# A change to a kernel

A Trainium2 kernel in raw Bass. Each change is traced through the code before it is run; then its result is given, and at the end why.

## The inputs

From the reference program:

~~~python
kernel_name = 'mk_recurrent_d2_jaxref_r8_1112e0'
~~~

The reference program's inputs, by name, type and shape:

~~~text
L0_attn_x: float32 [16, 256, 128]
L0_attn_W_qkv: float32 [384, 128]
L0_attn_W_out: float32 [128, 128]
L0_attn_b_out: float32 [128]
L0_ffn_gate_w: float32 [128, 8]
L0_ffn_w1: float32 [8, 128, 64]
L0_ffn_b1: float32 [8, 64]
L0_ffn_w2: float32 [8, 64, 128]
L0_ffn_b2: float32 [8, 128]
L1_attn_theta_K: float32 [128, 128]
L1_attn_theta_V: float32 [128, 128]
L1_attn_theta_Q: float32 [128, 128]
L1_attn_W0: float32 [128, 128]
L1_attn_b0: float32 [128]
L1_ffn_Wg: float32 [128, 8]
L1_ffn_W1: float32 [8, 128, 512]
L1_ffn_b1: float32 [8, 512]
L1_ffn_W2: float32 [8, 512, 128]
L1_ffn_b2: float32 [8, 128]
~~~

## The kernel

This version passes the check below. Parts that the changes do not touch are left out, as marked.

~~~python
from contextlib import ExitStack
import concourse.bass as bass
from concourse import mybir
F32 = mybir.dt.float32
BF16 = mybir.dt.bfloat16
I32 = mybir.dt.int32
U32 = mybir.dt.uint32
ALU = mybir.AluOpType
ACT = mybir.ActivationFunctionType
AX = mybir.AxisListType
P = 128
LN_EPS = 1e-5
ATT_EPS = 1e-6
NORM_EPS = 1e-9
LR = 0.01
RSQRT_SEED = 0x5F3759DF
EXP_FLOOR = -87.0
HUGE = float(1 << 60)
TILES = 4
LEVELS = 7
BASE = 16
FIRST = BASE.bit_length() - 1
BLOCKS = P // BASE
DIAG = BASE * (BASE + 1)
TILE_ROOM = BLOCKS * BASE * (P + 1)
NEWTON = 3
HALVES = 2
UNIT = HALVES * P
RING = 4
ROW = P + 2
COL_ID, COL_W = P, P + 1
CHOICES = 2
ENDS = ((0, 1), (1, 3), (3, 5), (5, 7), (7, 8))
ENDS_PE = (3, 4)
STORES = (0, 1, 2, 5, 6, 3, 4, 7)
YBUFS = 4
SLOT = P // TILES
PARTS = 3
XBUFS = 5
HALF = P // 2
GATES_LAG = 2
FIRST_IDLE = 12
IDLE = 2
WIDE = (0, 1, 6, 7)
FIRST_X = 2
ROOTS_TO = {0: 1, 1: 3, 3: 8}
ORDER = (
# ... lines 48 to 96 left out
def two_block_kernel(nc, x, W_qkv, W_out, b_out, gate_w, w1_0, b1_0, w2_0, b2_0,
                     theta_K, theta_V, theta_Q, W0, b0, Wg, W1, b1, W2, b2, out):
    seqs, seq_len, D = x.shape
    E = gate_w.shape[1]
    HID0 = E * w1_0.shape[2]
    F = W1.shape[2]
    assert D == P and seq_len == 2 * P
    n_tiles = seqs * seq_len // P
    groups = n_tiles // TILES
    J0 = HID0 // P
    JF = F // P
    HT = E * JF
    tokens = n_tiles * P
    REGION = tokens + UNIT
    MIN_UNITS = 3
    FIRST_UNITS = 1
    FIRST_ALL = FIRST_UNITS * E
    FILLINGS = 2 + RING
    GROUP_SENDS = 16 * CHOICES * TILES
    GW = TILES * P
    RATE = 2.0 * LR / D
    x_rows = x.rearrange("s (h p) d -> p (s h) d", p=P)
    out_rows = out.rearrange("s (h p) d -> p (s h) d", p=P)
    routed = nc.dram_tensor("routed", (E * REGION, ROW), F32, kind="Internal").ap()
    results = nc.dram_tensor("results", (CHOICES * tokens + (FILLINGS + YBUFS) * UNIT, D), F32, kind="Internal").ap()
    n_room = nc.dram_tensor("n_room", (TILES, TILE_ROOM), F32, kind="Internal").ap()
    inv_room = nc.dram_tensor("inv_room", (2, TILES, TILE_ROOM), F32, kind="Internal").ap()
    def whole_rows(room):
        return room[..., 0:P * P]
    def diagonal_blocks(room):
        return (room.rearrange("t (b x) -> (t b) x", b=BLOCKS)[:, 0:BASE * P]
                .rearrange("n (r c) -> n r c", c=P)[:, :, 0:BASE])
    ctx = ExitStack()
    with ctx:
        def sb(name, shape, dt=F32):
            return ctx.enter_context(nc.sbuf_tensor(name, shape, dt))
        def banks(name):
            return ctx.enter_context(nc.psum_tensor(name, [P, 2, 512], F32))
        def sem(name):
            return ctx.enter_context(nc.semaphore(name))
        x_all = sb("x_all", [P, n_tiles, D])
        w1_all = sb("w1_all", [P, E, F])
# ... lines 139 to 160 left out
        ident = sb("ident", [P, P])
# ... lines 162 to 165 left out
        before = sb("before", [P, P], BF16)
        ones_b = sb("ones_b", [P, P], BF16)
        region0 = sb("region0", [P, E])
# ... lines 169 to 190 left out
        GT = 2 * TILES
# ... lines 192 to 212 left out
        filled = sb("filled", [P, E])
        send = [sb(f"send{i}", [P, CHOICES, TILES, ROW]) for i in range(2)]
        cnt_f = sb("cnt_f", [1, E])
        cnt_i = sb("cnt_i", [1, E], I32)
        units_i = sb("units_i", [1, E], I32)
        bound_f = sb("bound_f", [1, E + 1])
        table = sb("table", [1, 2 * E + 2], I32)
        kT = sb("kT", [P, GW])
        qT = sb("qT", [P, GW])
        nT = [sb(f"nT_{i}", [P, TILES, P]) for i in range(2)]
        qkT = [sb(f"qkT_{i}", [P, TILES, P]) for i in range(2)]
        crossT = [sb(f"crossT_{i}", [P, TILES, P]) for i in range(2)]
        inv = [sb(f"inv_{i}", [P, 2, TILES, P]) for i in range(2)]
        xinvT, xinv = ([m[:, k, :, :] for m in inv] for k in range(2))
# ... lines 227 to 240 left out
        y_to = sb("y_to", [P, YBUFS, HALVES], U32)
        spare = sb("spare", [P, YBUFS, HALVES], I32)
        silu_first = sb("silu_first", [P, 1])
        y_wt = sb("y_wt", [P, HALVES])
        def mix1(first, end):
            return w1_all[:, first:end, :].rearrange("p g (t d) -> p (g t) d", d=D)
        res_lower = [w1_all[:, g, :].rearrange("p (a d) -> p a d", d=D) for g in range(groups - 1)] + [nT[0][:, :, :]]
        res_higher = [w2_all[:, g * TILES:(g + 1) * TILES, :] for g in range(groups)]
        psA, psB, psC, psD = (banks(n) for n in ("psA", "psB", "psC", "psD"))
        def rank_bank(g):
            return (psC[:, 1, GW - (TILES + 1) * E:GW] if g == groups - 1 else psA[:, 1, P:P + (TILES + 1) * E])
        def sum_ps_of(g):
            return (psD, psA, psB, psC)[g // 2][:, g % 2, :]
        def tiles(ps, n=TILES):
            return ps.rearrange("p (t d) -> p t d", d=P)[:, 0:n, :]
        def pairs(ps):
            return ps[:, :, :].rearrange("p b (t d) -> p b t d", t=2)
        def by_pair(m):
            return m.rearrange("p (b t) d -> p b t d", b=2)
# ... lines 260 to 274 left out
        dve_order = sem("dve_order")
        apart = sem("apart")
        table_ready = sem("table_ready")
        fill_in = sem("fill_in")
        prefilled = sem("prefilled")
        inv_zeroed = sem("inv_zeroed")
        n_out = sem("n_out")
        n_base_in = sem("n_base_in")
        inv_out = sem("inv_out")
        inv_in = sem("inv_in")
        all_landed = sem("all_landed")
        lower_in = [sem(f"lower_in{g}") for g in range(groups)]
        res_in = [sem(f"res_in{g}") for g in range(groups)]
        S = {n: sem(n) for n in (
            "roots0_ready", "roots1_ready", "xn0_ready", "xt0_ps", "xt0_ready", "v0_ps", "v0_ready", "lg0_read", "k0_ps", "k0_ready", "q0_ps",
            "q0_ready", "d_ready", "th_ready", "tanh_ready", "sel0_ready", "selb_ready", "tok_ready", "weights_ready",
            "kv0_ps", "kv0_ready", "selT_ps", "selT_ready", "att_ps", "z0_ready", "s0_raw", "s0_ready",
            "hid0_ps", "hg0_ready", "y0_ps", "gg0_ready", "silu0_ready", "x1_ready", "xn1_ready",
# ... lines 293 to 307 left out
            "hid_ps",
            "gelu_ready",
            "h1_free",
            "yb_ready",
            "yw_ready",
            *(f"y_sent{i}" for i in range(YBUFS)),
            "out_ps",
            "y_landed",
            "sum_ps", "mix_ready", "silu1_ready", "x2_ready", "x3_ps", "x3_ready", "x_out",
        )}
        SEEDED = {"y_landed": YBUFS, "unit_in": 1, "ring_free": RING, "h1_free": JF,
                  "gelu_ready": JF, "yw_ready": HALVES}
        def wait_on(eng, name, value):
            eng.wait_ge(S[name], value + SEEDED.get(name, 0))
        def blocks(m, lv, odd):
            return m.rearrange("p t (n a b) -> p t n a b", a=2, b=1 << lv)[:, :, :, odd, :]
        def halves(ps, lv, odd, g):
            if g in WIDE:
                return blocks(tiles(ps), lv, odd)
            return packed(ps, lv)
        def packed(ps, lv):
            return ps[:, 0:TILES * HALF].rearrange("p (t n b) -> p t n b", t=TILES, b=1 << lv)
        assert J0 == 4 and BASE == 16 and LEVELS == 7 and E == 8
        def gate_tiles(p):
            first = 0 if p < groups else TILES
            return slice(first, GT if p >= GATES_LAG else TILES)
        def first_pass(eng, work, unit_work):
            for entry in ORDER:
                g, step = entry.split(" ", 1)
                if g == "U":
                    what, *k = step.split()
                    unit_work(what, *map(int, k))
                else:
                    work(step, int(g))
        def resid_banks(g):
            return psD if g < FIRST_X else psC if g == groups - 1 else psB
        MAX_UNITS = (CHOICES * tokens) // UNIT + MIN_UNITS * E
        def unit_bounds(eng, first=0, last=E + 1):
            eng.wait_ge(table_ready, 1)
            return [eng.value_load(table[0:1, e:e + 1], min_val=FIRST_ALL, max_val=MAX_UNITS)
                    for e in range(first, last)]
        def other_units(eng, bounds, hid, out, between=lambda: None):
            for e in range(E):
                hid(bounds[e], e)
                out(bounds[e] - 1, e - 1 if e else E - 1, e)
                with eng.Fori(bounds[e] + 1, bounds[e + 1]) as u:
                    hid(u, e)
                    out(u - 1, e, e)
            between()
            out(bounds[E] - 1, E - 1, None)
        block = ctx.enter_context(nc.Block())
        @block.sync
        def _(sp):
            sp.dma_start(x_all[:, 0:TILES, :], x_rows[:, 0:TILES, :]).then_inc(x_in[0], 16)
            for n, w in ((NAT_Q, W_qkv[0:D, :]), (NAT_K, W_qkv[D:2 * D, :]),
                         (NAT_V, W_qkv[2 * D:3 * D, :]), (NAT_OUT, W_out),
# ... lines 364 to 389 left out
            def load_unit(u, row):
                wait_on(sp, "unit_in", u * 16)
                sp.sem_inc(apart, 1)
                wait_on(sp, "ring_free", u - RING + 1)
                sp.dma_start(ring[:, bass.ds(u % RING, 1), :, :].rearrange("p r a d -> p (r a) d"),
                             routed[bass.ds(row, UNIT), :].rearrange("(a p) d -> p a d", p=P)
                             ).then_inc(S["unit_in"], 16)
            def work(step, g):
# ... lines 398 to 405 left out
                elif step == "diag":
# ... lines 407 to 417 left out
                    elif g == 3:
                        sp.dma_start(b2_all[:, :, :].rearrange("p e d -> p (e d)"),
                                     b2.rearrange("(a e) d -> a (e d)", a=1).broadcast_to([P, E * D])).then_inc(w_l1, 16)
                elif step == "base":
                    if g == 0:
# ... lines 423 to 438 left out
            def unit_work(what, k=0):
                if what == "fill":
                    sp.wait_ge(table_ready, 1)
                    for e in range(E):
                        free = sp.value_load(table[0:1, E + 1 + e:E + 2 + e], min_val=e * REGION,
                                             max_val=e * REGION + tokens)
                        sp.dma_start(routed[bass.ds(free, UNIT), :].rearrange("(a p) d -> p a d", p=P),
                                     fill[:, e % 2, :, :]).then_inc(fill_in, 16)
                elif what == "load":
                    if k == 0:
                        wait_on(sp, "rows_landed", groups - 1)
                        sp.sem_inc(apart, 1)
                    load_unit(k, k % E * REGION + k // E * UNIT)
# ... lines 452 to 456 left out
            for e in range(E):
                with sp.Fori(bounds[e], bounds[e + 1]) as u:
                    load_unit(u, nc.s_assert_within((u - bounds[e] + FIRST_UNITS) * UNIT + e * REGION,
                                                    e * REGION, e * REGION + tokens))
            wait_on(sp, "unit_in", bounds[E] * 16)
            sp.sem_inc(apart, 1)
            sp.sem_inc(S["unit_in"], 2 * 16)
            def load_results(c, to, signal):
                for g in range(groups):
                    at = c * tokens + g * GW
                    sp.dma_start(to[g], results[at:at + GW, :].rearrange("(p t) d -> p t d", t=TILES)
                                 ).then_inc(signal[g], 16)
            wait_on(sp, "y_landed", bounds[E - 1])
            load_results(0, res_lower, lower_in)
            sp.wait_ge(all_landed, 1)
            load_results(1, res_higher, res_in)
            by_dve = 0
            for g in STORES:
                if g in ENDS_PE:
                    sp.wait_ge(S["x3_ready"], ENDS_PE.index(g) + 1)
                else:
                    by_dve += 1
                    sp.wait_ge(S["x2_ready"], by_dve)
                sp.dma_start(out_rows[:, g * TILES:(g + 1) * TILES, :],
                             x_all[:, g * TILES:(g + 1) * TILES, :]).then_inc(S["x_out"], 16)
            sp.wait_ge(S["x_out"], 16 * groups)
        @block.gpsimd
        def _(pool):
            done = [0]
            def ordered(ins):
                ins.then_inc(pool_order, 1)
                done[0] += 1
                pool.wait_ge(pool_order, done[0])
# ... lines 490 to 556 left out
            pool.sem_inc(S["y_landed"], SEEDED["y_landed"])
            def work(step, g):
                par = g % 2
                def ready(*names):
                    for n in names:
                        wait_on(pool, n, g + 1)
                    pool.sem_inc(apart, 1)
# ... lines 564 to 570 left out
                elif step.startswith("send"):
# ... lines 572 to 578 left out
                    for c in range(CHOICES):
                        pool.indirect_dma_start(
                            routed[:, :], bass.IndirectOffsetOnAxis(ap=slot[par][:, c, t:t + 1], axis=0),
                            send[par][:, c, t, :], None).then_inc(S["rows_sent"], 16)
            def send_results(u, buf):
                for a in range(HALVES):
                    wait_on(pool, "yw_ready", u * HALVES + a + 1)
                    pool.sem_inc(apart, 1)
                    pool.indirect_dma_start(
                        results[:, :], bass.IndirectOffsetOnAxis(ap=y_to[:, buf, a:a + 1], axis=0),
                        yw[:, buf, a, :], None).then_inc(S[f"y_sent{buf}"], 16)
                if not (isinstance(u, int) and u == 0):
                    pool.wait_ge(S[f"y_sent{(buf - 1) % YBUFS}"], (u - buf + (YBUFS if buf else 0)) * (16 * HALVES // YBUFS))
                    pool.sem_inc(S["y_landed"], 1)
            def unit_work(what, k=0):
                if what == "sent":
                    pool.wait_ge(S["rows_sent"], groups * GROUP_SENDS)
                    pool.sem_inc(S["rows_landed"], 1)
                elif what == "out":
                    send_results(k, k % YBUFS)
# ... lines 599 to 602 left out
                                         max_val=MAX_UNITS + YBUFS - 1)
            assert FIRST_ALL % YBUFS == 0
            with pool.Fori(FIRST_ALL, rounds_end, YBUFS) as u:
                for buf in range(YBUFS):
                    send_results(u + buf if buf else u, buf)
            pool.wait_ge(S[f"y_sent{YBUFS - 1}"], rounds_end * (16 * HALVES // YBUFS))
            pool.sem_inc(all_landed, 1)
        def load_small(act):
            act.dma_start(b1_nat[0:HT, :], b1.rearrange("e (j p) -> (e j) p", p=P)).then_inc(w_nat, 16)
            act.dma_start(b1_nat[HT:HT + J0, :], b1_0.rearrange("e h -> (e h)")
                          .rearrange("(j p) -> j p", p=P)).then_inc(w_nat, 16)
            act.dma_start(wv_gate0[:, D:], gate_w).then_inc(w_gates, 16)
            act.dma_start(res_gate1[:, D:], Wg).then_inc(w_gates, 16)
        @block.tensor
        def _(pe):
            mm = nc.tensor.matmul
            tr = nc.tensor.transpose
            def idle_products(n, to=psC[:, 1, 0:P]):
                for _ in range(n):
                    mm(to, ident[:, :], ident[:, :], start=True, stop=True)
# ... lines 623 to 631 left out
            tr(psD[:, 1, 3 * P:3 * P + HT + J0], b1_nat[:, :],
               ident[0:HT + J0, 0:HT + J0]).then_inc(prep_ps, 1)
            pe.sem_inc(S["h1_free"], SEEDED["h1_free"])
            def col(t):
                return slice(t * P, (t + 1) * P)
            def work(step, g):
                def ready(name, per=1, k=1):
                    wait_on(pe, name, g * per + k)
# ... lines 640 to 643 left out
                elif step == "wv":
                    pe.wait_ge(prep_sb, 1)
                    mm(psB[:, 0, 0:P], nat[:, NAT_V, :], woutT, start=True, stop=True).then_inc(prep_ps, 1)
                elif step == "weights":
                    pe.wait_ge(prep_sb, 3)
                    mm(psC[:, 0, 0:P], nat[:, NAT_TQ, :], w0T, start=True, stop=True)
                    mm(psB[:, 1, 0:P], nat[:, NAT_TK, :], w0T, start=True, stop=True).then_inc(prep_ps, 1)
                elif step == "xt0":
                    ready("xn0_ready")
# ... lines 653 to 880 left out
            def turn(u):
                pe.wait_ge(S["xu_ready"], u + 1)
                for a in range(HALVES):
                    last = tr(psB[:, 0, col(a)], xu[:, a, :], ident[:, :])
                last.then_inc(S["xuT_ps"], 1)
            def hid(u, e):
                pe.wait_ge(S["xuT_ready"], u + 1)
                for j in range(JF):
                    if j % 2 == 0:
                        wait_on(pe, "gelu_ready", (u - 1) * JF + j + 2)
                    last = mm(psA[:, j // 2, (j % 2) * UNIT:(j % 2 + 1) * UNIT],
                              w1_all[:, e, j * P:(j + 1) * P], xuT[:, :], start=True, stop=True)
                    if j % 2:
                        last.then_inc(S["hid_ps"], 1)
                turn(u + 1)
            def out(u, f, e):
                wait_on(pe, "yw_ready", u * HALVES)
                if e is None:
                    for a in range(HALVES):
                        for k in range(JF):
                            if a == 0:
                                wait_on(pe, "gelu_ready", u * JF + k + 1)
                            last = mm(psC[:, a, 0:D], h1T[:, k, a * P:(a + 1) * P],
                                      w2_all[:, f * JF + k, :], start=(k == 0), stop=(k == JF - 1))
                            if a == HALVES - 1:
                                last.then_inc(S["h1_free"], 1)
                        if a == 0:
                            last.then_inc(S["out_ps"], 1)
                    return
                for k in range(JF):
                    wait_on(pe, "gelu_ready", u * JF + k + 1)
                    for a in range(HALVES):
                        last = mm(psC[:, a, 0:D], h1T[:, k, a * P:(a + 1) * P],
                                  w2_all[:, f * JF + k, :], start=(k == 0), stop=(k == JF - 1))
                        if a == 0 and k == JF - 1:
                            last.then_inc(S["out_ps"], 1)
                    last.then_inc(S["h1_free"], 1)
            def first_out(u):
                wait_on(pe, "yw_ready", u * HALVES)
                for a in range(HALVES):
                    for k in range(JF):
                        if a == 0:
                            wait_on(pe, "gelu_ready", u * JF + k + 1)
                        last = mm(psB[:, 1, col(a)], h1T[:, k, a * P:(a + 1) * P],
                                  w2_all[:, u % E * JF + k, :], start=(k == 0), stop=(k == JF - 1))
                        if a == HALVES - 1:
                            last.then_inc(S["h1_free"], 1)
                    if a == 0:
                        last.then_inc(S["out_ps"], 1)
            def unit_work(what, k=0):
                if what == "first":
                    pe.wait_ge(w_l1, 16 * 3)
                    wait_on(pe, "s0_raw", groups)
                    wait_on(pe, "gg0_ready", groups)
                    wait_on(pe, "res_ready", groups - 1)
                    wait_on(pe, "lg1_read", groups - 1)
                    wait_on(pe, "rank_read", groups - 1)
                    turn(0)
                elif what == "hid":
                    load_bounds(BOUNDS_BY[k])
                    hid(k, k % E)
                elif what == "out":
                    first_out(k)
            bounds = []
            BOUNDS_BY = [min(max(2 * (k - 3), 0) + (k == FIRST_ALL - 1), E + 1) for k in range(FIRST_ALL)]
            def load_bounds(upto):
                if len(bounds) < upto:
                    bounds.extend(unit_bounds(pe, len(bounds), upto))
            first_pass(pe, work, unit_work)
            def lower(g):
                pe.wait_ge(lower_in[g], 16)
                if g == 0:
                    wait_on(pe, "s1_ready", groups)
                elif g == 4:
                    pe.wait_ge(S["xuT_ready"], bounds[E] + 1)
                elif g == 6:
                    wait_on(pe, "yw_ready", bounds[E] * HALVES)
                mm(sum_ps_of(g), ident[:, :], res_lower[g], start=True, stop=False)
            other_units(pe, bounds, hid, out, lambda: lower(0))
            for g in range(1, groups):
                lower(g)
            for g in range(groups):
                pe.wait_ge(res_in[g], 16)
                mm(sum_ps_of(g), ident[:, :], res_higher[g], start=False, stop=True).then_inc(S["sum_ps"], 1)
            for n, g in enumerate(ENDS_PE):
                pe.wait_ge(S["silu1_ready"], n + 1)
                mm(sum_ps_of(n), ident[:, :], x_all[:, g * TILES:(g + 1) * TILES, :], start=True, stop=False)
            for n, g in enumerate(ENDS_PE):
                pe.wait_ge(S["mix_ready"], g + 1)
                mm(sum_ps_of(n), ident[:, :], w1_all[:, g, :], start=False, stop=True).then_inc(S["x3_ps"], 1)
        @block.scalar
        def _(act):
            load_small(act)
            f = nc.scalar.activation
            act.sem_inc(S["gelu_ready"], SEEDED["gelu_ready"])
            def normalise(to, g, rstd, shift, first, signal):
                for t in range(TILES):
                    last = f(to[:, t, 0:D], x_all[:, g * TILES + t, :], ACT.Identity,
                             scale=rstd[:, first + t:first + t + 1], bias=shift[:, first + t:first + t + 1])
                last.then_inc(S[signal], 1)
            def work(step, g):
                par = g % 2
                def ready(name, per=1, k=1):
                    wait_on(act, name, g * per + k)
                if step == "wout":
                    act.wait_ge(prep_ps, 1)
                    f(wT[:, 0:4, :], tiles(psD[:, 0, :]), ACT.Copy).then_inc(prep_sb, 1)
                elif step == "wv":
                    act.wait_ge(prep_ps, 3)
                    f(wv_gate0[:, 0:D], psB[:, 0, 0:P], ACT.Copy).then_inc(prep_sb, 1)
                elif step == "weights":
                    f(wT[:, 4:7, :], tiles(psD[:, 1, :], 3), ACT.Copy)
                    f(b1T[:, :], psD[:, 1, 3 * P:3 * P + HT + J0], ACT.Copy).then_inc(prep_sb, 1)
                    act.wait_ge(prep_ps, 4)
                    f(m_out[:, :], psC[:, 0, 0:P], ACT.Copy).then_inc(prep_sb, 1)
                elif step == "cb0":
                    act.wait_ge(w_small, 16 * 2)
                    f(cb0[:, :], bias_rows[:, 1, :], ACT.Copy, scale=RATE).then_inc(prep_sb, 1)
                elif step == "ln0":
                    wait_on(act, "roots0_ready", 1 + sum(n <= g for n in ROOTS_TO if n))
                    if g:
                        wait_on(act, "xt0_ps", g)
                    normalise(xn, g, rstd0, shift0, g * TILES, "xn0_ready")
                elif step == "norm1":
                    ready("roots1_ready")
                    if g >= 2:
                        wait_on(act, "rows_landed", g - 1)
                    normalise(send[par][:, 0], g, rstd1, shift1, 0, "xn1_ready")
                elif step == "xt0":
                    ready("xt0_ps")
                    f(xnT0[par][:, :], psA[:, 0, :], ACT.Copy).then_inc(S["xt0_ready"], 1)
                elif step == "v":
                    ready("v0_ps")
                    f(by_pair(v0[:, :, :])[:, :, :, 0:D], pairs(psA)[:, :, :, 0:D],
                      ACT.Copy).then_inc(S["v0_ready"], 1)
                elif step == "kv":
                    ready("kv0_ps")
# ... lines 1018 to 1071 left out
                elif step == f"join{LEVELS - 1}":
                    lv = LEVELS - 1
                    ready(f"join{lv}_ps")
                    f(xinvT[par][0:HALF, :, HALF:P],
                      psD[0:HALF, 1, 0:TILES * HALF].rearrange("p (t d) -> p t d", t=TILES),
                      ACT.Copy).then_inc(S[f"xinvT{lv}_ready"], 1)
                elif step.startswith("half"):
                    lv = int(step[4:])
                    ready(f"p{lv}_ps")
                    f(blocks(pn, lv, 0), halves(psD[:, 0, :], lv, 0, g),
                      ACT.Copy).then_inc(S[f"p{lv}_ready"], 1)
                elif step == "turn":
                    ready("xt_ps")
                    f(xinv[par][0:HALF, :, 0:HALF],
                      psD[0:HALF, 0, 0:TILES * HALF].rearrange("p (t d) -> p t d", t=TILES),
                      ACT.Copy).then_inc(S[f"xinv{LEVELS - 2}_ready"], 1)
                elif step == "u1":
                    ready("u1_ps")
                    f(upd[:, 0::2, :], tiles(psD[:, 0, :], 2), ACT.Copy).then_inc(S["u1_ready"], 1)
                elif step == "u2":
                    ready("u2_ps")
                    f(upd[:, 1::2, :], tiles(psD[:, 0, :], 2), ACT.Copy).then_inc(S["u2_ready"], 1)
            def turned(u):
                act.wait_ge(S["xuT_ps"], u + 1)
                f(xuT[:, :], psB[:, 0, 0:UNIT], ACT.Copy).then_inc(S["xuT_ready"], 1)
            def gelus(u, e):
                for j in range(JF):
                    n = e * JF + j
                    if j % 2 == 0:
                        act.wait_ge(S["hid_ps"], u * (JF // 2) + j // 2 + 1)
                    wait_on(act, "h1_free", (u - 1) * JF + j + 1)
                    f(h1T[:, j, :], psA[:, j // 2, (j % 2) * UNIT:(j % 2 + 1) * UNIT], ACT.Gelu,
                      bias=b1T[:, n:n + 1]).then_inc(S["gelu_ready"], 1)
            def out(u, f, e):
                if e is not None:
                    gelus(u + 1, e)
            def unit_work(what, k=0):
                if what == "first":
                    turned(0)
                elif what == "hid":
                    turned(k + 1)
                elif what == "gelu":
                    gelus(0, 0)
                elif what == "out":
                    gelus(k + 1, (k + 1) % E)
                    if k > FIRST_ALL // 2 - 1:
                        bounds.extend(unit_bounds(act, len(bounds), len(bounds) + (E + 1) // 3))
            bounds = []
            first_pass(act, work, unit_work)
            other_units(act, bounds, lambda u, e: turned(u + 1), out)
            f(silu_first[:, :], b1T[:, 0:1], ACT.Silu)
            for g in range(groups):
                act.wait_ge(S["sum_ps"], g + 1)
                f(w1_all[:, g, :], sum_ps_of(g), ACT.Silu).then_inc(S["silu1_ready"], 1)
            for n, g in enumerate(ENDS_PE):
                act.wait_ge(S["x3_ps"], n + 1)
                f(x_all[:, g * TILES:(g + 1) * TILES, :], tiles(sum_ps_of(n)), ACT.Copy).then_inc(S["x3_ready"], 1)
        @block.vector
        def _(dve):
            v = nc.vector
            counted = [0]
            def link(ins):
                ins.then_inc(dve_order, 1)
                counted[0] += 1
                dve.wait_ge(dve_order, counted[0])
            def wait_apart(value, *signals):
                for s in signals:
                    dve.wait_ge(S[s], value)
                dve.sem_inc(apart, 1)
            def weight_products():
                dve.wait_ge(prep_ps, 4)
                dve.wait_ge(prep_sb, 3)
                dve.sem_inc(apart, 1)
                v.tensor_tensor(res_gate1[:, 0:D], tvT, psB[:, 1, 0:P], ALU.subtract).then_inc(prep_dve, 1)
                dve.wait_ge(prep_dve, 1)
                v.tensor_scalar(res_gate1[:, 0:D], res_gate1[:, 0:D], RATE, None, ALU.mult).then_inc(prep_dve, 1)
                dve.sem_inc(S["ring_free"], SEEDED["ring_free"])
                dve.sem_inc(S["yw_ready"], SEEDED["yw_ready"])
                v.tensor_copy(filled[:, :], region0[:, :]).then_inc(prep_dve, 1)
                dve.wait_ge(prep_dve, 3)
            def split_b2():
# ... lines 1153 to 1170 left out
            def moments(stats, mv, first, n, x_first):
                for t in range(n):
                    last = v.bn_stats(stats[:, first + t, :], x_all[:, x_first + t:x_first + t + 1, :])
                link(last)
                for t in range(n):
                    last = v.bn_aggr(mv[:, first + t, :], stats[:, first + t, :])
                link(last)
            def inverse_roots(rstd, shift, mv, first, n, signal):
                ts = slice(first, first + n)
                r, a, ve, sd = rstd[:, ts], nt_a[:, 0:n], var_e[:, 0:n], seed[:, 0:n]
                link(v.tensor_scalar(ve, mv[:, ts, 1], LN_EPS, None, ALU.add))
                link(v.tensor_scalar(sd, ve.bitcast(I32), 1, None, ALU.logical_shift_right))
                link(v.tensor_scalar(r.bitcast(I32), sd, -1.0, float(RSQRT_SEED), ALU.mult, ALU.add))
                for _ in range(NEWTON):
                    link(v.scalar_tensor_tensor(a, r, -0.5, r, ALU.mult, ALU.mult))
                    link(v.tensor_tensor(a, a, ve, ALU.mult))
                    link(v.scalar_tensor_tensor(r, a, 1.5, r, ALU.add, ALU.mult))
                v.scalar_tensor_tensor(shift[:, ts], mv[:, ts, 0], -1.0, r, ALU.mult,
                                       ALU.mult).then_inc(S[signal], 1)
            def shifted(lg, ts, signal):
                m = max_lg[:, ts]
                link(v.tensor_reduce(m, lg, AX.X, ALU.max))
                v.tensor_tensor(by_pair(d_lg[:, ts, :]), lg,
                                by_pair(m.unsqueeze(2)).broadcast_to([P, 2, 2, E]),
                                ALU.subtract).then_inc(S[signal], 1)
            def within(m, size, row, col, rows, cols):
                at = row * BASE + col
                return (m.rearrange("n (i x) -> n i x", x=size * (BASE + 1))[:, :, at:at + rows * BASE]
                        .rearrange("n i (r c) -> n i r c", c=BASE)[:, :, :, 0:cols])
# ... lines 1200 to 1226 left out
            def work(step, g):
                par = g % 2
                group = slice(g * TILES, (g + 1) * TILES)
                def ready(name, per=1, k=1):
                    wait_on(dve, name, g * per + k)
                def four(m):
                    return m.unsqueeze(1).broadcast_to([P, TILES, P])
                def odd_mask(lv):
                    return blocks(four(mask_lv[:, lv - FIRST, :].bitcast(I32)), lv, 1)
                def gates_of(m):
                    return m[:, gate_tiles(g)]
                def each(m, n=E):
                    return m.unsqueeze(2).broadcast_to([P, m.shape[1], n])
                def twice(m):
                    return m.unsqueeze(1).broadcast_to([P, CHOICES, *m.shape[1:]])
# ... lines 1242 to 1350 left out
                elif step == "resid":
# ... lines 1352 to 1354 left out
                    v.tensor_tensor(by_pair(res[g % XBUFS][:, :, :]), pairs(resid_banks(g))[:, :, :, 0:D],
                                    by_pair(four(cb0[:, :])), ALU.subtract).then_inc(S["res_ready"], 1)
                elif step == "slots":
                    if g + GATES_LAG < groups:
# ... lines 1359 to 1365 left out
                    v.tensor_tensor(filled[:, :], filled[:, :], rank_ps[:, TILES * E:],
                                    ALU.add).then_inc(S["rank_read"], 1)
                    ready("rank_read")
                    link(v.tensor_tensor(pick[:, :, c], choice[:, :, c], twice(place[:, :, :]), ALU.mult))
                    link(v.tensor_reduce(slot_f[:, :, :], pick[:, :, c], AX.X, ALU.add))
                    v.tensor_copy(slot[par][:, :, :], slot_f[:, :, :]).then_inc(S["slots_ready"], 1)
                    if g == groups - 2:
                        link(v.scalar_tensor_tensor(filled[:, :], region0[:, :], float(FIRST_UNITS * UNIT),
                                                    filled[:, :], ALU.add, ALU.max))
                    if g == groups - 1:
                        make_table()
                elif step == "gram_n":
                    if g == 0:
# ... lines 1379 to 1411 left out
            def make_table():
# ... lines 1413 to 1421 left out
                                         cnt_f[:, e:e + 1], ALU.add))
                link(v.tensor_scalar(units_i[:, 0:1], bound_f[:, E:E + 1], float(YBUFS - 1), None, ALU.add))
                v.tensor_scalar(table[:, 2 * E + 1:2 * E + 2], units_i[:, 0:1], YBUFS.bit_length() - 1,
                                YBUFS.bit_length() - 1, ALU.logical_shift_right, ALU.logical_shift_left)
                v.tensor_copy(table[:, E + 1:2 * E + 1], filled[0:1, :])
                v.tensor_copy(table[:, 0:E + 1], bound_f[:, :]).then_inc(table_ready, 1)
            def take(u):
                wait_on(dve, "unit_in", u * 16 + 16)
                v.tensor_scalar(xu[:, :, :],
                                ring[:, bass.ds(u % RING, 1), :, 0:D].rearrange("p r a d -> p (r a) d"),
                                1.0, None, ALU.mult).then_inc(S["xu_ready"], 1)
            def take_ahead(u):
                dve.wait_ge(S["xuT_ps"], u + 2)
                take(u + 2)
            def results_of(u, f, ps, one_bank=False):
                wait_on(dve, "yw_ready", u * HALVES)
                wait_on(dve, "y_landed", u - YBUFS + 1)
                at = ring[:, bass.ds(u % RING, 1), :, :]
                mine = bass.ds(u % YBUFS, 1)
                v.tensor_scalar(y_to[:, mine, :].rearrange("p r a -> p (r a)").unsqueeze(2),
                                at[:, :, :, COL_ID:COL_ID + 1].bitcast(I32)
                                .rearrange("p r a d -> p (r a) d"), 0.0, None, ALU.add)
                v.tensor_scalar(y_wt[:, :].unsqueeze(2), at[:, :, :, COL_W:COL_W + 1]
                                .rearrange("p r a d -> p (r a) d"), 1.0, None,
                                ALU.mult).then_inc(S["ring_free"], 1)
                wait_on(dve, "ring_free", u + 1)
                for a in range(HALVES):
                    last = v.tensor_scalar(yb[:, a, :], b2_all[:, f, :], y_wt[:, a:a + 1], None, ALU.mult)
                last.then_inc(S["yb_ready"], 1)
                wait_on(dve, "yb_ready", u + 1)
                for a in range(HALVES):
                    if a == 0 and not one_bank:
                        wait_on(dve, "out_ps", u + 1)
                    else:
                        wait_on(dve, "h1_free", (u + 1) * JF)
                    v.scalar_tensor_tensor(yw[:, mine, a, :], ps[:, a:a + 1, :], y_wt[:, a:a + 1], yb[:, a:a + 1, :],
                                           ALU.mult, ALU.add).then_inc(S["yw_ready"], 1)
            def unit_work(what, k=0):
                if what == "first":
                    take(0)
                    dve.wait_ge(S["xuT_ps"], 1)
                    take(1)
                elif what == "hid":
                    take_ahead(k)
                elif what == "out":
                    results_of(k, k % E, tiles(psB[:, 1, :], HALVES), True)
                    if k > FIRST_ALL // 2 - 1:
                        bounds.extend(unit_bounds(dve, len(bounds), len(bounds) + (E + 1) // 3))
            bounds = []
            first_pass(dve, work, unit_work)
            other_units(dve, bounds, lambda u, e: take_ahead(u), lambda u, f, e: results_of(u, f, psC[:, :, 0:D]))
            wait_on(dve, "yw_ready", bounds[E] * HALVES)
            for n in range(YBUFS - 1):
                wait_on(dve, "y_landed", bounds[E] + n - YBUFS + 1)
                mine = bass.ds((bounds[E] + n) % YBUFS, 1)
                v.tensor_scalar(y_to[:, mine, :].rearrange("p r a -> p (r a)").unsqueeze(2),
                                spare[:, mine, :].rearrange("p r a -> p (r a)").unsqueeze(2), 0.0, None,
                                ALU.add).then_inc(S["yw_ready"], HALVES)
            def finish(first, end):
                ts = slice(first * TILES, end * TILES)
                m = mix1(first, end)
                dve.wait_ge(S["silu1_ready"], end)
                v.tensor_tensor(m, s1[:, ts, :], m, ALU.mult).then_inc(S["mix_ready"], end - first)
                if first not in ENDS_PE:
                    dve.wait_ge(S["mix_ready"], end)
                    v.tensor_tensor(x_all[:, ts, :], x_all[:, ts, :], m, ALU.add).then_inc(S["x2_ready"], end - first)
            dve.wait_ge(S["s1_ready"], groups)
            for first, end in ENDS:
                finish(first, end)
_INS = ['L0_attn_x', 'L0_attn_W_qkv', 'L0_attn_W_out', 'L0_attn_b_out', 'L0_ffn_gate_w', 'L0_ffn_w1',
        'L0_ffn_b1', 'L0_ffn_w2', 'L0_ffn_b2', 'L1_attn_theta_K', 'L1_attn_theta_V',
        'L1_attn_theta_Q', 'L1_attn_W0', 'L1_attn_b0', 'L1_ffn_Wg', 'L1_ffn_W1', 'L1_ffn_b1',
        'L1_ffn_W2', 'L1_ffn_b2']
_OUTS = [((16, 256, 128), 'float32')]
def kernel(**inputs):
    import numpy as _np
# ... lines 1498 to 1502 left out
    for name in _INS:
        a = _np.ascontiguousarray(inputs[name])
        arrays[f"in_{name}_dram"] = a
        args.append(nc.dram_tensor(f"in_{name}_dram", a.shape, _mybir.dt.from_np(a.dtype), kind="ExternalInput").ap())
    for i, (shape, dtype) in enumerate(_OUTS):
        dt = _mybir.dt.from_np(_np.dtype(dtype))
        args.append(nc.dram_tensor(f"out_{i}_dram", shape, dt, kind="ExternalOutput").ap())
# ... lines 1510 to 1514 left out
~~~

## The check

Each version is built for the chip and then run in the instruction-level simulator with its race detector on. The run must end, and the outputs must be finite and agree with the reference within bounds. A version can fail by a data race, a semaphore race, a deadlock, NaN or inf, wrong values, a read of memory that it has not written, or a refusal by the build. The simulator fills memory that was never written with NaN and refuses most reads of bytes that still belong to an earlier tile.

## Change 1, to the kernel above

~~~diff
--- before.py
+++ after.py
@@ -30,9 +30,7 @@
 ROW = P + 2
 COL_ID, COL_W = P, P + 1
 CHOICES = 2
-ENDS = ((0, 1), (1, 3), (3, 5), (5, 7), (7, 8))
-ENDS_PE = (3, 4)
-STORES = (0, 1, 2, 5, 6, 3, 4, 7)
+ENDS = ((0, 1), (1, 2), (2, 4), (4, 6), (6, 7), (7, 8))
 YBUFS = 4
 SLOT = P // TILES
 PARTS = 3
@@ -217,6 +215,10 @@
         units_i = sb("units_i", [1, E], I32)
         bound_f = sb("bound_f", [1, E + 1])
         table = sb("table", [1, 2 * E + 2], I32)
+        held = sb("held", [1, groups - 1, 2])
+        held_i = sb("held_i", [1, groups - 1, 2], I32)
+        reach_f = sb("reach_f", [1, groups - 1, 2])
+        reach = sb("reach", [1, (groups - 1) * 2], I32)
         kT = sb("kT", [P, GW])
         qT = sb("qT", [P, GW])
         nT = [sb(f"nT_{i}", [P, TILES, P]) for i in range(2)]
@@ -250,7 +252,7 @@
         def rank_bank(g):
             return (psC[:, 1, GW - (TILES + 1) * E:GW] if g == groups - 1 else psA[:, 1, P:P + (TILES + 1) * E])
         def sum_ps_of(g):
-            return (psD, psA, psB, psC)[g // 2][:, g % 2, :]
+            return (psD, psA, psB, psC)[(g - 1) // 2][:, (g - 1) % 2, :]
         def tiles(ps, n=TILES):
             return ps.rearrange("p (t d) -> p t d", d=P)[:, 0:n, :]
         def pairs(ps):
@@ -283,6 +285,9 @@
         inv_out = sem("inv_out")
         inv_in = sem("inv_in")
         all_landed = sem("all_landed")
+        half_ps = sem("half_ps")
+        reach_ready = sem("reach_ready")
+        sum_sb = sem("sum_sb")
         lower_in = [sem(f"lower_in{g}") for g in range(groups)]
         res_in = [sem(f"res_in{g}") for g in range(groups)]
         S = {n: sem(n) for n in (
@@ -311,9 +316,8 @@
             "yb_ready",
             "yw_ready",
             *(f"y_sent{i}" for i in range(YBUFS)),
-            "out_ps",
             "y_landed",
-            "sum_ps", "mix_ready", "silu1_ready", "x2_ready", "x3_ps", "x3_ready", "x_out",
+            "sum_ps", "mix_ready", "silu1_ready", "x2_ready", "x_out",
         )}
         SEEDED = {"y_landed": YBUFS, "unit_in": 1, "ring_free": RING, "h1_free": JF,
                   "gelu_ready": JF, "yw_ready": HALVES}
@@ -461,22 +465,32 @@
             wait_on(sp, "unit_in", bounds[E] * 16)
             sp.sem_inc(apart, 1)
             sp.sem_inc(S["unit_in"], 2 * 16)
-            def load_results(c, to, signal):
-                for g in range(groups):
-                    at = c * tokens + g * GW
-                    sp.dma_start(to[g], results[at:at + GW, :].rearrange("(p t) d -> p t d", t=TILES)
-                                 ).then_inc(signal[g], 16)
+            def load_results(c, g, to, signal):
+                at = c * tokens + g * GW
+                sp.dma_start(to[g], results[at:at + GW, :].rearrange("(p t) d -> p t d", t=TILES)
+                             ).then_inc(signal[g], 16)
+            def units_for(g, c):
+                return sp.value_load(reach[0:1, 2 * g + c:2 * g + c + 1], min_val=FIRST_ALL, max_val=MAX_UNITS)
+            sp.wait_ge(reach_ready, 1)
+            for g in range(groups - 2):
+                wait_on(sp, "y_landed", units_for(g, 0))
+                sp.sem_inc(apart, 1)
+                load_results(0, g, res_lower, lower_in)
+            wait_on(sp, "y_landed", units_for(0, 1))
+            sp.sem_inc(apart, 1)
+            load_results(1, 0, res_higher, res_in)
             wait_on(sp, "y_landed", bounds[E - 1])
-            load_results(0, res_lower, lower_in)
+            sp.sem_inc(apart, 1)
+            for g in range(groups - 2, groups):
+                load_results(0, g, res_lower, lower_in)
+            for g in range(1, groups - 1):
+                wait_on(sp, "y_landed", units_for(g, 1))
+                sp.sem_inc(apart, 1)
+                load_results(1, g, res_higher, res_in)
             sp.wait_ge(all_landed, 1)
-            load_results(1, res_higher, res_in)
-            by_dve = 0
-            for g in STORES:
-                if g in ENDS_PE:
-                    sp.wait_ge(S["x3_ready"], ENDS_PE.index(g) + 1)
-                else:
-                    by_dve += 1
-                    sp.wait_ge(S["x2_ready"], by_dve)
+            load_results(1, groups - 1, res_higher, res_in)
+            for g in range(groups):
+                sp.wait_ge(S["x2_ready"], g + 1)
                 sp.dma_start(out_rows[:, g * TILES:(g + 1) * TILES, :],
                              x_all[:, g * TILES:(g + 1) * TILES, :]).then_inc(S["x_out"], 16)
             sp.wait_ge(S["x_out"], 16 * groups)
@@ -905,15 +919,13 @@
                             if a == HALVES - 1:
                                 last.then_inc(S["h1_free"], 1)
                         if a == 0:
-                            last.then_inc(S["out_ps"], 1)
+                            last.then_inc(half_ps, 1)
                     return
                 for k in range(JF):
                     wait_on(pe, "gelu_ready", u * JF + k + 1)
                     for a in range(HALVES):
                         last = mm(psC[:, a, 0:D], h1T[:, k, a * P:(a + 1) * P],
                                   w2_all[:, f * JF + k, :], start=(k == 0), stop=(k == JF - 1))
-                        if a == 0 and k == JF - 1:
-                            last.then_inc(S["out_ps"], 1)
                     last.then_inc(S["h1_free"], 1)
             def first_out(u):
                 wait_on(pe, "yw_ready", u * HALVES)
@@ -925,8 +937,6 @@
                                   w2_all[:, u % E * JF + k, :], start=(k == 0), stop=(k == JF - 1))
                         if a == HALVES - 1:
                             last.then_inc(S["h1_free"], 1)
-                    if a == 0:
-                        last.then_inc(S["out_ps"], 1)
             def unit_work(what, k=0):
                 if what == "first":
                     pe.wait_ge(w_l1, 16 * 3)
@@ -949,25 +959,19 @@
             first_pass(pe, work, unit_work)
             def lower(g):
                 pe.wait_ge(lower_in[g], 16)
-                if g == 0:
+                if g == 1:
                     wait_on(pe, "s1_ready", groups)
-                elif g == 4:
+                elif g == 5:
                     pe.wait_ge(S["xuT_ready"], bounds[E] + 1)
-                elif g == 6:
+                elif g == 7:
                     wait_on(pe, "yw_ready", bounds[E] * HALVES)
                 mm(sum_ps_of(g), ident[:, :], res_lower[g], start=True, stop=False)
-            other_units(pe, bounds, hid, out, lambda: lower(0))
+            other_units(pe, bounds, hid, out, lambda: lower(1))
+            for g in range(2, groups):
+                lower(g)
             for g in range(1, groups):
-                lower(g)
-            for g in range(groups):
                 pe.wait_ge(res_in[g], 16)
                 mm(sum_ps_of(g), ident[:, :], res_higher[g], start=False, stop=True).then_inc(S["sum_ps"], 1)
-            for n, g in enumerate(ENDS_PE):
-                pe.wait_ge(S["silu1_ready"], n + 1)
-                mm(sum_ps_of(n), ident[:, :], x_all[:, g * TILES:(g + 1) * TILES, :], start=True, stop=False)
-            for n, g in enumerate(ENDS_PE):
-                pe.wait_ge(S["mix_ready"], g + 1)
-                mm(sum_ps_of(n), ident[:, :], w1_all[:, g, :], start=False, stop=True).then_inc(S["x3_ps"], 1)
         @block.scalar
         def _(act):
             load_small(act)
@@ -1120,12 +1124,11 @@
             first_pass(act, work, unit_work)
             other_units(act, bounds, lambda u, e: turned(u + 1), out)
             f(silu_first[:, :], b1T[:, 0:1], ACT.Silu)
-            for g in range(groups):
-                act.wait_ge(S["sum_ps"], g + 1)
+            act.wait_ge(sum_sb, 1)
+            f(mix1(0, 1), mix1(0, 1), ACT.Silu).then_inc(S["silu1_ready"], 1)
+            for g in range(1, groups):
+                act.wait_ge(S["sum_ps"], g)
                 f(w1_all[:, g, :], sum_ps_of(g), ACT.Silu).then_inc(S["silu1_ready"], 1)
-            for n, g in enumerate(ENDS_PE):
-                act.wait_ge(S["x3_ps"], n + 1)
-                f(x_all[:, g * TILES:(g + 1) * TILES, :], tiles(sum_ps_of(n)), ACT.Copy).then_inc(S["x3_ready"], 1)
         @block.vector
         def _(dve):
             v = nc.vector
@@ -1369,6 +1372,8 @@
                     link(v.tensor_tensor(pick[:, :, c], choice[:, :, c], twice(place[:, :, :]), ALU.mult))
                     link(v.tensor_reduce(slot_f[:, :, :], pick[:, :, c], AX.X, ALU.add))
                     v.tensor_copy(slot[par][:, :, :], slot_f[:, :, :]).then_inc(S["slots_ready"], 1)
+                    if g < groups - 1:
+                        v.tensor_copy(held[:, g, :], filled[0:1, E - 2:E])
                     if g == groups - 2:
                         link(v.scalar_tensor_tensor(filled[:, :], region0[:, :], float(FIRST_UNITS * UNIT),
                                                     filled[:, :], ALU.add, ALU.max))
@@ -1425,6 +1430,16 @@
                                 YBUFS.bit_length() - 1, ALU.logical_shift_right, ALU.logical_shift_left)
                 v.tensor_copy(table[:, E + 1:2 * E + 1], filled[0:1, :])
                 v.tensor_copy(table[:, 0:E + 1], bound_f[:, :]).then_inc(table_ready, 1)
+                def per_group(m):
+                    return m.unsqueeze(1).broadcast_to([1, groups - 1, 2])
+                link(v.tensor_tensor(reach_f[:, :, :], held[:, :, :], per_group(region0[0:1, E - 2:E]), ALU.subtract))
+                link(v.tensor_scalar(held_i[:, :, :], reach_f[:, :, :], float(UNIT - 1), None, ALU.add))
+                link(v.tensor_scalar(held_i[:, :, :], held_i[:, :, :], UNIT.bit_length() - 1, None,
+                                     ALU.logical_shift_right))
+                link(v.tensor_scalar(reach_f[:, :, :], held_i[:, :, :], float(FIRST_UNITS), -float(FIRST_UNITS),
+                                     ALU.max, ALU.add))
+                v.tensor_tensor(reach[:, :].rearrange("a (p e) -> a p e", e=2), reach_f[:, :, :],
+                                per_group(bound_f[:, E - 2:E]), ALU.add).then_inc(reach_ready, 1)
             def take(u):
                 wait_on(dve, "unit_in", u * 16 + 16)
                 v.tensor_scalar(xu[:, :, :],
@@ -1433,7 +1448,7 @@
             def take_ahead(u):
                 dve.wait_ge(S["xuT_ps"], u + 2)
                 take(u + 2)
-            def results_of(u, f, ps, one_bank=False):
+            def results_of(u, f, ps, by_halves=False):
                 wait_on(dve, "yw_ready", u * HALVES)
                 wait_on(dve, "y_landed", u - YBUFS + 1)
                 at = ring[:, bass.ds(u % RING, 1), :, :]
@@ -1450,8 +1465,8 @@
                 last.then_inc(S["yb_ready"], 1)
                 wait_on(dve, "yb_ready", u + 1)
                 for a in range(HALVES):
-                    if a == 0 and not one_bank:
-                        wait_on(dve, "out_ps", u + 1)
+                    if a == 0 and by_halves:
+                        dve.wait_ge(half_ps, 1)
                     else:
                         wait_on(dve, "h1_free", (u + 1) * JF)
                     v.scalar_tensor_tensor(yw[:, mine, a, :], ps[:, a:a + 1, :], y_wt[:, a:a + 1], yb[:, a:a + 1, :],
@@ -1464,30 +1479,36 @@
                 elif what == "hid":
                     take_ahead(k)
                 elif what == "out":
-                    results_of(k, k % E, tiles(psB[:, 1, :], HALVES), True)
+                    results_of(k, k % E, tiles(psB[:, 1, :], HALVES))
                     if k > FIRST_ALL // 2 - 1:
                         bounds.extend(unit_bounds(dve, len(bounds), len(bounds) + (E + 1) // 3))
             bounds = []
             first_pass(dve, work, unit_work)
-            other_units(dve, bounds, lambda u, e: take_ahead(u), lambda u, f, e: results_of(u, f, psC[:, :, 0:D]))
-            wait_on(dve, "yw_ready", bounds[E] * HALVES)
-            for n in range(YBUFS - 1):
-                wait_on(dve, "y_landed", bounds[E] + n - YBUFS + 1)
-                mine = bass.ds((bounds[E] + n) % YBUFS, 1)
-                v.tensor_scalar(y_to[:, mine, :].rearrange("p r a -> p (r a)").unsqueeze(2),
-                                spare[:, mine, :].rearrange("p r a -> p (r a)").unsqueeze(2), 0.0, None,
-                                ALU.add).then_inc(S["yw_ready"], HALVES)
+            other_units(dve, bounds, lambda u, e: take_ahead(u),
+                        lambda u, f, e: results_of(u, f, psC[:, :, 0:D], e is None))
+            def spare_places():
+                wait_on(dve, "yw_ready", bounds[E] * HALVES)
+                for n in range(YBUFS - 1):
+                    wait_on(dve, "y_landed", bounds[E] + n - YBUFS + 1)
+                    mine = bass.ds((bounds[E] + n) % YBUFS, 1)
+                    v.tensor_scalar(y_to[:, mine, :].rearrange("p r a -> p (r a)").unsqueeze(2),
+                                    spare[:, mine, :].rearrange("p r a -> p (r a)").unsqueeze(2), 0.0, None,
+                                    ALU.add).then_inc(S["yw_ready"], HALVES)
+            dve.wait_ge(lower_in[0], 16)
+            dve.wait_ge(res_in[0], 16)
+            v.tensor_tensor(mix1(0, 1), mix1(0, 1), res_higher[0], ALU.add).then_inc(sum_sb, 1)
             def finish(first, end):
                 ts = slice(first * TILES, end * TILES)
                 m = mix1(first, end)
                 dve.wait_ge(S["silu1_ready"], end)
                 v.tensor_tensor(m, s1[:, ts, :], m, ALU.mult).then_inc(S["mix_ready"], end - first)
-                if first not in ENDS_PE:
-                    dve.wait_ge(S["mix_ready"], end)
-                    v.tensor_tensor(x_all[:, ts, :], x_all[:, ts, :], m, ALU.add).then_inc(S["x2_ready"], end - first)
+                dve.wait_ge(S["mix_ready"], end)
+                v.tensor_tensor(x_all[:, ts, :], x_all[:, ts, :], m, ALU.add).then_inc(S["x2_ready"], end - first)
             dve.wait_ge(S["s1_ready"], groups)
             for first, end in ENDS:
                 finish(first, end)
+                if first == 0:
+                    spare_places()
 _INS = ['L0_attn_x', 'L0_attn_W_qkv', 'L0_attn_W_out', 'L0_attn_b_out', 'L0_ffn_gate_w', 'L0_ffn_w1',
         'L0_ffn_b1', 'L0_ffn_w2', 'L0_ffn_b2', 'L1_attn_theta_K', 'L1_attn_theta_V',
         'L1_attn_theta_Q', 'L1_attn_W0', 'L1_attn_b0', 'L1_ffn_Wg', 'L1_ffn_W1', 'L1_ffn_b1',
~~~

### Trace

1. Hunks in order.
- ENDS gets six ranges; ENDS_PE and STORES go.
- New SBUF `held`, `held_i`, `reach_f`, `reach`, a few dozen bytes each.
- `sum_ps_of` shifts by one: g=1,2 psD; 3,4 psA; 5,6 psB; 7 psC bank 0.
- Semaphores `half_ps`, `reach_ready`, `sum_sb` added; `out_ps`, `x3_ps`, `x3_ready` removed.
- SP: result loads per group, gated by `y_landed` against `reach`; stores wait on `x2_ready`.
- PE: the last `out` increments `half_ps`; `lower` covers g=1..7; the x3 matmuls go.
- ACT: in-place Silu on `mix1(0, 1)` after `sum_sb`; groups 1..7 wait `sum_ps >= g`.
- DVE "slots": copy of `filled[0:1, E - 2:E]` into `held[:, g, :]`.
- DVE `make_table`: computes `reach`.
- DVE: `results_of` waits; `spare_places` moved after `finish(0, 1)`; group 0 summed on DVE.

Shapes: n_tiles 32, groups 8, tokens 4096, E 8, FIRST_ALL 8, GW 512. `base_inverse`, `kernel`, `make_table`, `split_b2` and `work` are partly left out.

2. The `held` copy and its neighbours on DVE. For g = 6 the printed order is:
- the add into `filled`, `.then_inc(S["rank_read"], 1)`, then `ready("rank_read")`;
- two linked instructions, then `v.tensor_copy(slot[par]..., slot_f...).then_inc(S["slots_ready"], 1)`;
- `v.tensor_copy(held[:, g, :], filled[0:1, E - 2:E])`, with no increment;
- `link(v.scalar_tensor_tensor(filled[:, :], region0[:, :], float(FIRST_UNITS * UNIT), filled[:, :], ALU.add, ALU.max))`.

Is the read of `filled` ordered after the add? Yes, `ready("rank_read")` stands between them. Is the write of `filled` at g = 6 ordered after the copy's read? `link` increments on the writer and waits afterwards; no wait precedes it, and the copy carries no semaphore. This is a read followed at once by a write of the same bytes on one engine.

3. How much that pair weighs. The Trainium skill, "PSUM — Partial Sum Buffer", states that the VectorE queue is strict FIFO. The Trainium skill, "VectorE: DVE Perf Modes", warns that consecutive DVE instructions without a semaphore are unsafe for read-after-write; for write-after-read the Trainium skill does not say. The kernel itself guards this kind of pair elsewhere: `wait_on(dve, "yw_ready", u * HALVES)` at the head of `results_of` has DVE wait on its own increments before overwriting `y_wt` and `yb`. Before the change the last reader of `filled` at g = 6 was closed by `ready("rank_read")`; the new read has no such line. The values differ too: the max lifts `filled` to at least `region0 + 256`, though `max(..., FIRST_UNITS)` in `reach_f` hides that. The pair is unordered by any semaphore on every schedule. For g = 0..5 the next write of `filled` lies in the next group's "slots", with linked instructions of other steps between, by an ORDER that is left out.

4. First read of `held` in `make_table` at g = 7: the linked max at g = 6 completes after the copy in queue order, and links at g = 7 follow; all seven rows g = 0..6 are written. `reach_f`, `held_i` are chained by `link`; the last instruction reads `reach_f` after a link and `bound_f` several links after its writes. The float-to-I32 write and the shift are exact for counts up to 4096 + 255. Range: reach = bound[e] + max(units, 1) − 1, at least 8, at most bound[e+1]. SP reads it after `sp.wait_ge(reach_ready, 1)`.

5. Are the result rows landed when SP loads them early? `y_landed >= n` means units 0..n−1 landed. Units 0..7 hold the first 256 rows of each expert; bounds[e]..bounds[e+1]−1 hold the rest. If choice 0 is the lower expert index (at most 6), rows of groups 0..g need units below bound[6] + ceil(held6/256) − 1, which is `units_for(g, 0)`; choice 1 needs the same for expert 7. Example: held7 after group 0 is 128, units 1, reach = bound[7]. With held7 = 896 after group 6, units 4, reach = bound[7] + 3. This holds provided slots rise in group order, as `filled` suggests. Later scatters write other rows of `results`.

6. Are the destinations free? `res_lower[g]` is `w1_all[:, g, :]` for g ≤ 6, the weights of expert g. For g ≤ 5 the wait is at least bound[6], so every unit of experts 0..5 has landed, and `hid` of those units is done. g = 6 and 7 wait on `bounds[E - 1]`, after all units of expert 6. `res_higher[g]` is `w2_all[:, 4g:4g+4, :]`; rows of 512 floats give JF = 4, so this is expert g's w2. g = 0..6 wait at least bound[7]; g = 7 waits `all_landed`. All closed.

7. Deadlock through the moved `spare_places`? SP first waits `unit_in >= bounds[E]*16`, which needs `ring_free` for unit bounds[E]−5 only. Pool increments `y_landed` for unit u−1 in `send_results(u)`, so `y_landed = n` needs unit n's `yw_ready`. Without the spare places the count reaches bounds[E]−1. DVE now waits `lower_in[0]` and `res_in[0]` before `spare_places`. `res_in[0]` needs reach(0,1) ≤ bounds[E]−1, and the g ≤ 5 loads need reach(g,0) ≤ bound[7]. Expert 7 as the higher choice collects about a quarter of 4096 tokens, near 4 units, so bounds[E] is near bound[7] + 3 and reach(0,1) = bound[7]; `MIN_UNITS = 3` points the same way, in lines left out. The wait passes. `finish(0, 1)` needs only `sum_sb`, then ACT's Silu, which follows ACT's last `turned` and `gelus`. After it the spares release `rounds_end` and `all_landed`. If bounds[E] is a multiple of 4, `all_landed` comes without spares, and reach(g,1) = bounds[E] would never be met. That needs group 6's count to reach the last unit: possible, dependent on data and on the unseen bounds. The old spare waits went up to y_landed = bounds[E]−1 only.

8. PSUM banks. `lower(1)` writes psD bank 0 after `s1_ready`; g = 2 follows in PE order. g = 3, 4 use psA, and PE has waited `gelu_ready` for the last unit in `out`. g = 5, 6 use psB after `xuT_ready >= bounds[E] + 1`; bank 1 was last read in the first pass, covered by `yw_ready`. g = 7 uses psC bank 0 after `yw_ready >= bounds[E]*2`. Each group owns one bank, start then stop. `sum_ps` counts 1..7 for g = 1..7, matching ACT's wait.

9. `half_ps` has one increment and one wait; DVE reads psC bank 0 while PE writes bank 1. Other units wait `h1_free >= (u + 1) * JF` for both halves, a stronger wait than before. The group 0 add has both inputs in SBUF from partition 0, shape [128, 4, 128]. `silu1_ready` counts 1..8; `mix_ready` and `x2_ready` step 1, 2, 4, 6, 7, 8, and SP waits g + 1 in order. ACT's write of `w1_all[:, g, :]` follows PE's reads through `sum_ps`.

10. Weighing. The unguarded read of `filled` before its overwrite at g = 6 (steps 2, 3) occurs on every schedule, in the first pass, before anything in the tail. The hang of step 7 is only possible and comes later. The doubt is whether same-engine write-after-read counts as unordered; the kernel's own self-waits suggest it does. The forecast is a data race on `filled`.

Verdict before the run: it fails with a data race (chance of passing: 33 in 100).

### Result

The version failed with a data race.

~~~text
RaceCondition: Single-core race (core 0)
WRITE(filled) without proper synchronization with prior op READ(filled) which is DVE instruction #777, but this WRITE is only synchronized with DVE instructions through #775.
Prior Instruction I-7173 : DVE TensorCopy out=[dt.float32@held_set+12:[[14, 1], [1, 2]]] in=[dt.float32@filled_set+6:[[8, 1], [1, 2]]] 
Current Instruction I-7174 : DVE TensorScalarPtr out=[dt.float32@filled_set:[[8, 128], [1, 8]]] in=[dt.float32@region0_set:[[8, 128], [1, 8]], 256, dt.float32@filled_set:[[8, 128], [1, 8]]] op0=AluOpType.add reverse0=False op1=AluOpType.max reverse1=False apply_transpose=False is_tensor_scalar_addr=False is_scalar_tensor_tensor=True is_tensor_tensor_scan=False negate_second_output=False  update:S[dve_order]++1
~~~

## Trying a fix

Steps 2 and 3 found it: #777 is the `held` copy for g = 6 (offset +12), I-7174 the max overwriting `filled`, ordered only through #775. The copy needs its own increment and wait; `link` supplies both, also for g = 0..5.

~~~diff
--- before.py
+++ after.py
@@ -1374,5 +1374,5 @@
                     v.tensor_copy(slot[par][:, :, :], slot_f[:, :, :]).then_inc(S["slots_ready"], 1)
                     if g < groups - 1:
-                        v.tensor_copy(held[:, g, :], filled[0:1, E - 2:E])
+                        link(v.tensor_copy(held[:, g, :], filled[0:1, E - 2:E]))
                     if g == groups - 2:
                         link(v.scalar_tensor_tensor(filled[:, :], region0[:, :], float(FIRST_UNITS * UNIT),
~~~

`link` makes DVE wait for the copy before the max is issued, and its running count covers the seven added increments. No new wait crosses engines. What remains is the tail that the race hid: if `bounds[E]` is a multiple of 4 and `units_for(6, 1)` equals it, SP waits for a `y_landed` count that Pool never reaches. That depends on the drawn data, so a pass is likely but not certain. Chance of passing: 77 in 100.

The patched version deadlocked.

~~~text
DeadlockException: Deadlock detected!
simulate(): machine quiescent with 19 timeline(s) still parked — deadlock:
  The program has branches, so an instruction said to be still to come may never run.
  Core 0: SP is stuck at I-1014 (EventSemaphore, just before kernel.py:470): y_landed (Sem240) is 39 and must be >= 40. Everything found on this core that adds to it has run; PL I-1718 (EventSemaphore, just after kernel.py:601) is the last in program order.
  Core 0: ACT is stuck at I-5691 (Activation, kernel.py:1131): sum_ps (Sem
~~~

### A second try, on top of the first

The race is gone; the deadlock it hid shows. With the seed of 4, SP has `y_landed` count 35 and wants 36. `send_results(u)` adds one for unit u - 1, and none for u = 0, so Pool's rounds give `rounds_end - 1`: `rounds_end` is 36. ACT is past group 0, so the spare places do not depend on the parked load. `reach` is at most `bounds[E]`, likely 36 here: no spare unit follows unit 35 to report it. Change 1's `units_for(g, 1)` wait, likely at g = 6, needs exactly that report, where the old code used only `all_landed`. Pool must count the last unit too. The place is after its final `y_sent` wait, where that unit has landed; clamping SP's wait would admit unlanded rows.

~~~diff
--- before.py
+++ after.py
@@ -621,4 +621,5 @@
                     send_results(u + buf if buf else u, buf)
             pool.wait_ge(S[f"y_sent{YBUFS - 1}"], rounds_end * (16 * HALVES // YBUFS))
+            pool.sem_inc(S["y_landed"], 1)
             pool.sem_inc(all_landed, 1)
         def load_small(act):
~~~

The count now ends at `rounds_end`, never below `bounds[E]`, so every `reach` wait can pass, and the increment follows the landing of the last unit's rows. It comes after all other `y_landed` increments in Pool's order, so a wait that does not count it should see no semaphore race. The remaining risk is a fault in the tail's sums and stores that the deadlock kept from running; their counts trace cleanly. Chance of passing: 88 in 100.

The patched version passed the check.

The run confirms both edits together: the race and the deadlock are gone and the outputs agree; the patched version was not run on a chip. Both faults are cured, and the early loads stay. DVE now also waits after the `held` copies of g = 0..5, where no run showed a fault. That the rounds cover `bounds[E]` rests partly on Pool's left-out load of `rounds_end`, and that `reach` is at most `bounds[E]` rests on left-out lines of `make_table`. The message does not print which `g` parked: `units_for(0, 1)` had passed and is at least `bounds[E - 1]`, so it is a `units_for(g, 1)` wait with `g` from 1 to 6.

## Why change 1 failed

The first message gives the rule: a DVE write must be ordered by a wait or an explicit drain after an earlier read of the same bytes, on the same engine too. Before the change, `ready("rank_read")` covered the add, the last printed access to `filled` before the max.

The second fault's rule: a wait on a count can pass only if the program adds that many. A count raised for unit u - 1 when unit u is sent leaves the last unit uncounted unless a line after the loop adds it. Before the change no load of the higher choice had a `y_landed` wait of its own; `all_landed` reported the last unit to them.

Harm from this same-engine write-after-read on a chip is unsettled. The missing count is the program's own and would hang a chip too, on data that reaches it.

The trace in hindsight. The forecast was right. Steps 2 and 3 decided it, and the result settles step 10's doubt for the simulator.

Step 7 found the second fault as well: its case of `bounds[E]` a multiple of 4 is what the deadlock bears out. Step 10 called that hang "only possible"; with the check's inputs it happens once the race is mended. Step 7's "The wait passes", on `reach(0,1)`, held: ACT got past group 0.

Step 3: "The values differ too" holds only for an expert with fewer than 256 rows; otherwise the max leaves `filled` unchanged. Step 9: "a stronger wait than before" holds only for the units after the first pass; those of the first pass already waited on `h1_free` for both halves through `one_bank`.

Left-out lines carried step 7's `MIN_UNITS` and bounds, step 5's choice 0 as the lower expert, step 3's remark on g = 0..5 and step 8's claim that `yw_ready` covers the last read of psB bank 1.

To carry over. When a read is added to an engine's stream in raw Bass, look at the next writer of those bytes on the same engine, including one under a condition such as `g == groups - 2`. A helper like `link` waits after its instruction, so it must wrap the earlier access or an instruction between the two, not only the later one. When a new wait uses an existing count, work out the largest value it can ask for and the last value the program reaches.
